# A change to a kernel

A Trainium2 kernel in raw Bass. Each change is traced through the code before it is run; then its result is given, and at the end why.

## The inputs

From the reference program:

~~~python
kernel_name = 'mk_macaron_d2_jaxref_r8_69f16f'
~~~

The reference program's inputs, by name, type and shape:

~~~text
L0_attn_x: float32 [16, 256, 128]
L0_attn_w_qkv: float32 [384, 128]
L0_attn_w_proj: float32 [128, 128]
L0_ffn_W_r: float32 [128, 128]
L0_ffn_W_k: float32 [128, 128]
L0_ffn_W_v: float32 [128, 128]
L0_ffn_mu_r: float32 [128]
L0_ffn_mu_k: float32 [128]
L1_attn_Wq: float32 [128, 128]
L1_attn_bq: float32 [128]
L1_attn_Wk: float32 [128, 128]
L1_attn_Wv: float32 [128, 128]
L1_attn_bv: float32 [128]
L1_attn_Wo: float32 [128, 128]
L1_attn_bo: float32 [128]
L1_attn_lna_w: float32 [128]
L1_attn_lnb_w: float32 [128]
L1_attn_lnc_w: float32 [8]
L1_attn_lnd_w: float32 [8]
L1_attn_lq_w: float32 [8, 8]
L1_attn_lq_b: float32 [8]
L1_attn_lk_w: float32 [8, 8]
L1_attn_lk_b: float32 [8]
L1_attn_lv_w: float32 [8, 8]
L1_attn_lv_b: float32 [8]
L1_attn_threshold: float32 []
L1_attn_temp_base: float32 []
L1_attn_factor: float32 []
L1_ffn_Wr: float32 [128, 8]
L1_ffn_br: float32 [8]
L1_ffn_W1: float32 [8, 128, 256]
L1_ffn_b1: float32 [8, 256]
L1_ffn_W2: float32 [8, 256, 128]
L1_ffn_b2: float32 [8, 128]
~~~

## The kernel

This version passes the check below. Parts that the changes do not touch are left out, as marked.

~~~python
from contextlib import ExitStack
import numpy as np
import concourse.bass as bass
from concourse import mybir
F32 = mybir.dt.float32
BF16 = mybir.dt.bfloat16
I32 = mybir.dt.int32
ALU = mybir.AluOpType
ACT = mybir.ActivationFunctionType
AX = mybir.AxisListType
P = 128
B, T, C = 16, 256, 128
H, HD = 16, 8
# ... lines 14 to 28 left out
ND = FIRST + AHEAD + 1
# ... lines 30 to 35 left out
MIN_SIZE, MAX_ITER = 64, 3
# ... lines 37 to 43 left out
SAFE = 60.0
SC = HD ** -0.25
INV_SQRT = HD ** -0.5
# ... lines 47 to 56 left out
W_Q0, W_K0, W_V0, W_P0, W_R, W_K, W_V, W_Q1, W_O1, W_K1, W_V1 = range(11)
def macaron_kernel(nc, a, out):
    ctx = ExitStack()
    with ctx:
# ... lines 61 to 82 left out
        def sem(name):
            if name not in made:
                made[name] = ctx.enter_context(nc.semaphore(name))
            return made[name]
# ... lines 87 to 94 left out
        vp_all = sb("vp_all", [P, B, NT * C])
        w_t = sb("w_t", [P, 11, C])
# ... lines 97 to 103 left out
        MU_R, MU_K, LNA, LNB, BV, THR, TMP, FAC = range(8)
        rows = sb("rows", [P, 7, C])
        R_BQ, R_BO, R_LQ, R_LK, R_LV, R_LNC, R_LND = range(7)
        per_head = sb("per_head", [P, 5, HD])
        v_bias = sb("v_bias", [P, C])
        br_row = sb("br_row", [P, EXP])
        head_w = sb("head_w", [P, 3, HD])
        block_w = sb("block_w", [P, 3, C])
        block_mask = sb("block_mask", [P, H, HD])
        bv_rep = sb("bv_rep", [P, P])
        ident = sb("ident", [P, P])
        ident_b = sb("ident_b", [P, P], BF16)
        ones = sb("ones", [P, P])
# ... lines 117 to 158 left out
        hvar = sb("hvar", [P, GT * H])
# ... lines 160 to 165 left out
        ml = sb("ml", [P, NT, 2, H])
        ml32 = sb("ml32", [2 * H, T])
        ml_rest = sb("ml_rest", [2 * H, T])
# ... lines 169 to 174 stand in the diff
        s_du = sb("s_du", [P, NT, H])
        s_den = sb("s_den", [P, NT, H])
        s_rec = sb("s_rec", [P, NT, H])
# ... lines 178 to 180 left out
        o_prev = sb("o_prev", [P, NT * C])
# ... lines 182 to 186 left out
        DIFF, LIM, DONE, KEEP, CW, UP, DN, GUP, GDN, T0, T1, NW, BND = range(13)
        temps = sb("temps", [P, 5, MAX_ITER])
        TEMP, T_POS, T_SAFE, T_LN, Q_SC = range(5)
        ctl_i = sb("ctl_i", [P, 2], I32)
        path = sb("path", [P, 1], I32)
# ... lines 192 to 246 left out
        ps_q = pb("ps_q", [P, 2, 512])
        ps_k = pb("ps_k", [P, 2, 512])
        ps_o = pb("ps_o", [P, 2, 512])
        ps_m = pb("ps_m", [P, 2, 512])
        MIX_BANK = [ps_m[:, 0, :], ps_o[:, 1, :], ps_k[:, 1, :], ps_o[:, 0, :]]
# ... lines 252 to 266 left out
        def col(j):
            return cols[:, j:j + 1]
        def c1(j):
            return ctl[:, j:j + 1]
# ... lines 271 to 322 left out
        def redo_causal(eng, general):
            eng.wait_ge(sem("setup_vector"), 5)
# ... lines 325 to 374 left out
        def late_keys(it, b):
            if it or not isinstance(b, int):
                return []
            return [(g, b - 3 * i) for i, g in enumerate(range(KEYS_LATE + 1, NG)) if 0 <= b - 3 * i <= 4]
        def any_path(eng, fast, general):
            eng.wait_ge(sem("path_ready"), 1)
            with eng.If(eng.value_load(path[0:1, 0:1], min_val=0, max_val=1) > 0):
# ... lines 382 to 386 left out
        def _(sp):
            def load(lot, dst, src):
                sp.dma_start(dst, src).then_inc(sem(lot), 16)
                LOTS[lot] = LOTS.get(lot, 0) + 16
            def load_x(lot, b0, b1):
                load(lot, x[:, b0:b1, :].rearrange("p b (t c) -> p (b t) c", c=C),
                     a["L0_attn_x"].rearrange("b (t p) c -> p (b t) c", p=P)[:, b0 * NT:b1 * NT, :])
            load("weights_in_max_in", w_nat[:, 0:3, :], a["L0_attn_w_qkv"].rearrange("(s o) c -> o s c", s=3))
            load_x("weights_in_max_in", 0, 1)
            for j, name in ((4, "L0_ffn_W_r"), (5, "L0_ffn_W_k"), (6, "L0_ffn_W_v"), (3, "L0_attn_w_proj"),
                            (7, "L1_attn_Wq"), (8, "L1_attn_Wo")):
                load("weights_in_max_in", w_nat[:, j, :], a[name])
            for j, name in ((MU_R, "L0_ffn_mu_r"), (MU_K, "L0_ffn_mu_k"), (LNA, "L1_attn_lna_w")):
                load("weights_in_max_in", col(j), a[name].rearrange("(p o) -> p o", o=1))
            load_x("near_x_in_stored", 1, 4)
            for j, name in enumerate(("L1_attn_lq_w", "L1_attn_lk_w", "L1_attn_lv_w")):
                load("vectors_in_max_out", head_w[:, j, :], bass.AP(a[name].tensor, 0, [[0, H], [HD, HD], [1, HD]]))
# ... lines 404 to 411 stand in the diff
            for j, name in ((THR, "L1_attn_threshold"), (TMP, "L1_attn_temp_base"), (FAC, "L1_attn_factor")):
                load("vectors_in_max_out", col(j), on_all(a[name], [[1, 1]]))
            for j, name in ((R_BQ, "L1_attn_bq"), (R_BO, "L1_attn_bo")):
                load("vectors_in_max_out", rows[:, j, :], on_all(a[name], [[1, C]]))
            load("vectors_in_max_out", br_row[:, :], on_all(a["L1_ffn_br"], [[1, EXP]]))
            load("vectors_in_max_out", wr[:, :], a["L1_ffn_Wr"])
            load("vectors_in_max_out", b2[:, :], a["L1_ffn_b2"])
            load_x("far_x_in_window_in", 4, B)
            sp.wait_ge(sem("consts"), MASK_CONSTS)
            load("loaded", w1[:, :, :], a["L1_ffn_W1"].rearrange("e h f -> h e f"))
            load("loaded", w2[:, :, :], a["L1_ffn_W2"].rearrange("e (t p) h -> p (e t) h", p=P))
# ... lines 423 to 425 left out
            def general_rows():
                sp.wait_ge(sem("fast_scores"), B * HP)
                for p in range(2):
                    sp.dma_start(k_st[p][ROW_WIN:ROWS_P2, :, :],
                                 k_const[ROW_WIN:ROWS_P2, :].unsqueeze(1).broadcast_to([ROWS_P2 - ROW_WIN, H, T]))\
                        .then_inc(sem("operands_in"), 16)
                    sp.dma_start(q_st[p][ROW_WIN:ROW_WIN + 1, :, :],
                                 ones_b[0:1, :].unsqueeze(1).broadcast_to([1, H, T])).then_inc(sem("operands_in"), 16)
# ... lines 434 to 470 left out
            def max_rows(n, p):
                sp.wait_ge(sem("ml_rest"), n * 2 + 2)
                hold()
                sp.dma_start(bass.AP(scr_m.tensor, p * 3 * 2 * H * T, [[T, 2 * H], [2 * H * T, 3], [1, T]]),
                             ml_parts[:, :, :]).then_inc(sem("vectors_in_max_out"), 16)
                sp.wait_ge(sem("vectors_in_max_out"), n * 16 + 16 + LOTS["vectors_in_max_out"])
# ... lines 477 to 480 left out
            def key_parts(g, src=parts):
                sp.wait_ge(sem("K_parts"), g + 1)
                for u in range(GB):
                    for j, n in enumerate(PARTS):
                        sp.dma_start(scr_x[g * GB + u].rearrange("(i c t) -> c i t", c=C, t=T)[:, 3 * j:3 * j + n, :],
                                     src[:, u, j, :].unsqueeze(1).broadcast_to([P, n, T])).then_inc(sem("K_out"), 16)
# ... lines 487 to 536 left out
            def causal_operands(f, p, half):
# ... lines 538 to 541 left out
                for j, n in enumerate(PARTS):
                    sp.dma_start(scr_x[f].rearrange("(i c t) -> c i t", c=C, t=T)[:, 3 * j:3 * j + n, :],
                                 parts[:, 1, j, :].unsqueeze(1).broadcast_to([P, n, T])).then_inc(sem("k_parts_out"), 16)
# ... lines 545 to 572 left out
            for i in range(NC):
                sp.dma_start(slots_in[i].rearrange("(i p) c -> p i c", p=P),
                             blank.unsqueeze(1).broadcast_to([P, QUADS * QT, C])).then_inc(sem("near_x_in_stored"), 16)
# ... lines 576 to 633 left out
        def _(pool):
            done = [0]
            def const(ins):
                ins.then_inc(sem("consts"), 1)
# ... lines 638 to 719 left out
            def causal_last_parts(f):
                pool.wait_ge(sem("part_mid"), f + 1)
                pool.tensor_tensor(parts[:, :, 2, :], rest[:, :, :], parts[:, :, 1, :], ALU.subtract)\
                    .then_inc(sem("parts_ready"), 1)
            def causal_values(n, p):
                if not isinstance(n, int) or n >= 2:
# ... lines 726 to 738 left out
            def causal_round(n, p, half):
                first, second, after = within(n, 0, B - 4), within(n, 2, B), within(n, 0, B - 2)
                parts_next = within(n, 1, B - 2)
                causal_keep(n, 0)
                if first:
                    mix_step(mix1(n + 3), norm1(n + 3))
                causal_keep(n, 1)
# ... lines 746 to 757 stand in the diff
                if first:
                    mix_add(mix1(n + 3), n + 3)
                causal_keep(n, 5)
# ... lines 761 to 781 left out
            causal_last_parts(0)
# ... lines 783 to 788 left out
            causal_last_parts(1)
# ... lines 790 to 938 left out
        def _(act):
# ... lines 940 to 943 left out
            def rsqrt(pre, n, per, var, tmp, res, scale=1.0):
                act.wait_ge(named(pre, "_mom"), (n * per + per) * (2 if per > 1 else 1))
                act.activation(tmp, var, ACT.Ln, scale=scale, bias=EPS).then_inc(named(pre, "_rstd"), 1)
                act.wait_ge(named(pre, "_rstd"), before(pre, "_rstd") + n * 2 + 1)
                act.activation(res, tmp, ACT.Exp, scale=-0.5).then_inc(named(pre, "_rstd"), 1)
            def token_norm(l, mv, lnv, rstd):
                rsqrt("T", l, NT, mv[:, 0:NT, 1], lnv[:, 0:NT], rstd[:, 0:NT])
            def ffn_tokens(i, l, bank):
# ... lines 952 to 954 left out
                copy(y_t[:, 1:T + 1], MIX_BANK[bank][:, 0:T]).then_inc(sem("T_ytc"), 1)
            def ffn_hidden(i, bank):
# ... lines 957 to 962 left out
                act.activation(rec[:, :], r, ACT.Relu, scale=-1.0).then_inc(sem("F_ln"), 1)
                act.wait_ge(sem("F_ln"), i * 3 + 1)
                act.activation(er[:, :], er[:, :], ACT.Exp, scale=-1.0).then_inc(sem("F_ln"), 1)
                act.wait_ge(sem("F_ln"), i * 3 + 2)
                act.activation(er[:, :], er[:, :], ACT.Ln, bias=1.0).then_inc(sem("F_ln"), 1)
            def ffn_sigmoid(i):
                act.wait_ge(sem("F_sum"), i + 1)
                act.activation(rec[:, :], er[:, :], ACT.Exp, scale=-1.0).then_inc(sem("F_rec"), 1)
# ... lines 971 to 980 left out
            def causal_front(n, l):
# ... lines 982 to 985 left out
                copy(qk32[:, 0, :], ps_m[:, 1, 0:T], INV_SQRT).then_inc(sem("qk32"), 1)
# ... lines 987 to 996 left out
            def maxima(n, causal):
                if causal:
                    act.wait_ge(sem("ml_m"), n + 1)
                    act.activation(ml[:, :, 1, :], ml[:, :, 0, :], ACT.Exp, bias=-CLIP).then_inc(sem("ml_l"), 1)
# ... lines 1001 to 1025 left out
            def causal_parts(f):
                act.wait_ge(sem("G_qk"), f + 1)
                copy(qk32[:, 0, :], ps_m[:, 0, 0:T], INV_SQRT).then_inc(sem("qk32"), 1)
# ... lines 1029 to 1033 left out
            def causal_values(f):
                act.wait_ge(sem("G_v"), f + 1)
                if not isinstance(f, int) or f >= 1:
                    act.wait_ge(sem("fast_v"), f)
                copy(v_tok[:, :, :, :].rearrange("p t h d -> p (t h d)"), ps_m[:, 0, 0:T]).then_inc(sem("G_vc"), 1)
            def causal_exps(n, hp):
# ... lines 1040 to 1043 left out
                act.activation(e_buf[g % 2][:, hp * 2 % HG:hp * 2 % HG + 2, 0:3 * P], ps_k[:, :, 0:3 * P],
                               ACT.Exp, bias=SHIFT).then_inc(sem("fast_exp"), 1)
# ... lines 1046 to 1049 left out
            def max_exps(n):
                act.wait_ge(sem("row_maxima"), n + 1)
                act.activation(emax[:, :, :, :], rmax[:, :, :, :], ACT.Exp, bias=SHIFT).then_inc(sem("max_exps"), 1)
            def value_sums(n):
                act.wait_ge(sem("v_sums"), n + 1)
                copy(vs[:, :, :, :].rearrange("p s h d -> p (s h d)"), ps_m[:, 1, 0:3 * P]).then_inc(sem("v_sums_c"), 1)
# ... lines 1056 to 1061 stand in the diff
                if before:
                    max_exps(n - 1)
                if first:
                    ffn_tokens(mix1(n + 3), norm1(n + 3), 0)
                if before:
                    evacuate_heads(n - 1)
                causal_exps(n, 1)
                causal_exps(n, 2)
# ... lines 1070 to 1075 stand in the diff
                    ffn_sigmoid(mix1(n + 3))
                if ahead:
                    token_norm(norm2(n + 2), mv, lnv, rstd)
                causal_exps(n, 4)
                if isinstance(n, int) and n == B - 2:
                    mix_norm(0)
# ... lines 1082 to 1087 stand in the diff
                    ffn_hidden(mix2(n - 2), 1)
                causal_exps(n, 6)
                if isinstance(n, int) and n == B - 2:
                    mix_tokens(0, 0)
                if isinstance(n, int) and n == B - 1:
# ... lines 1093 to 1111 left out
            def mix_logits(m, pre="M"):
                act.wait_ge(named(pre, "_lmax"), before(pre, "_lmax") + turn(m) + 1)
                to = lexp_s[part((m - ND) // 2)][:, m % 2 * GT:m % 2 * GT + GT, :] if chosen(m) else lexp[:, 0:GT, :]
                act.activation(to, eq_[:, :, 0, :], ACT.Exp).then_inc(named(pre, "_lexp"), 1)
# ... lines 1116 to 1195 left out
            def pair_exps(n, hp):
# ... lines 1197 to 1200 left out
                act.activation(e_buf[g % 2][:, hp * 2 % HG:hp * 2 % HG + 2, :], (ps_q, ps_k)[hp % 2][:, :, :],
                               ACT.Exp).then_inc(sem("fast_exp"), 1)
# ... lines 1203 to 1256 left out
            for k in range(3):
                act.wait_ge(sem("setup_tensor"), k + 1)
                for j in range(4 * k, min(4 * k + 4, 9)):
# ... lines 1260 to 1264 left out
                    if j == W_Q1:
                        last = act.activation(dst, src, ACT.Copy, scale=col(LNA))
                    else:
                        last = copy(dst, src)
                last.then_inc(sem("setup_scalar"), 1)
# ... lines 1270 to 1292 left out
            ffn_sigmoid(mix1(2))
            token_norm(norm1(3), mv, lnv, rstd)
            causal_parts(1)
# ... lines 1296 to 1309 stand in the diff
            ffn_tokens(mix2(B - 2), norm3(B - 2), 1)
            ffn_hidden(mix2(B - 2), 1)
            ffn_sigmoid(mix2(B - 2))
# ... lines 1313 to 1391 left out
        def _(pe):
# ... lines 1393 to 1400 left out
            def ffn_hidden(i, bank):
# ... lines 1402 to 1406 left out
                mm(bank[:, 0:T], w_t[:, W_K, :], xk[:, :], start=True, stop=True).then_inc(sem("F_rk"), 1)
# ... lines 1408 to 1418 left out
            def causal_front(n, l):
# ... lines 1420 to 1422 left out
                mm(ps_m[:, 1, T:2 * T], w_t[:, W_K0, :], z_t[:, 0:T], start=True, stop=True).then_inc(sem("G_qk"), 1)
# ... lines 1424 to 1427 left out
            def queries_keys(f):
                pe.wait_ge(sem("T_ytc"), norm2(f) + 1)
                mm(ps_m[:, 0, 0:T], w_t[:, W_Q0, :], z_t[:, 0:T], start=True, stop=True)
                mm(ps_m[:, 0, T:2 * T], w_t[:, W_K0, :], z_t[:, 0:T], start=True, stop=True).then_inc(sem("G_qk"), 1)
# ... lines 1432 to 1512 left out
            def value_sums(n, p):
# ... lines 1514 to 1517 left out
                mm(ps_m[:, 1, 0:P], ones[:, :], v1, start=False, stop=True)
                mm(ps_m[:, 1, P:2 * P], behind[:, :], v1, start=True, stop=True)
                mm(ps_m[:, 1, 2 * P:3 * P], ones[:, :], v0, start=True, stop=False)
                mm(ps_m[:, 1, 2 * P:3 * P], ones[:, :], v1, start=False, stop=True).then_inc(sem("v_sums"), 1)
            def causal_round(n, p, half):
                before, first, second, ahead = within(n, 1, B), within(n, 0, B - 4), within(n, 2, B), within(n, 0, B - 3)
                b = n - 1
                for hp in range(HP):
# ... lines 1526 to 1533 left out
                    elif hp == 1:
                        if isinstance(n, int) and n == B - 1:
# ... lines 1536 to 1542 left out
                    elif hp == 3:
                        if second:
                            if within(n, 3, B):
                                pe.wait_ge(sem("F_gated"), mix2(n - 3) + 1)
                            tokens_t("T", norm3(n - 2), y_b, MIX_BANK[1], NT)
                        if first:
# ... lines 1549 to 1554 stand in the diff
                        if before:
                            causal_project(b)
                        if ahead:
# ... lines 1558 to 1570 left out
                    elif hp == 7:
                        if ahead:
                            values_front(n + 2)
                        if isinstance(n, int) and n == B - 2:
# ... lines 1575 to 1580 stand in the diff
                    last = tr(ps_m[:, 0, t * P:(t + 1) * P], o_prev[:, t * P:(t + 1) * P])
                last.then_inc(sem("query_t"), 1)
                pe.wait_ge(sem("query_tc"), f + 1)
                for t in range(NT):
                    last = mm(ps_m[:, 1, t * P:(t + 1) * P], o_t[:, t * P:(t + 1) * P], block_w[:, 0, :],
# ... lines 1586 to 1591 left out
            def maxima_scores(n, p, causal):
                pe.wait_ge(sem("operands_in"), n * 64 + 128)
                q, k = q_st[p], k_st[p]
                for h in range(H):
                    pe.wait_ge(sem("max_done"), n * H + h + 1)
                    o = ps_q[:, h % 2, :]
# ... lines 1598 to 1885 left out
            def change_sum(it, bank):
                pe.wait_ge(sem("d_total"), it + 1)
                mm(ps_m[:, bank, 0:1], ones[:, :], dtot[:, :], start=True, stop=True).then_inc(sem("d_sum"), 1)
# ... lines 1889 to 1996 left out
            for k in range(3):
                for j in range(4 * k, min(4 * k + 4, 9)):
                    last = tr(SQUARES[k][:, (j % 4) * P:(j % 4 + 1) * P], w_nat[:, j, :])
                last.then_inc(sem("setup_tensor"), 1)
# ... lines 2001 to 2004 left out
            pe.wait_ge(sem("setup_scalar"), 3)
            tokens_t("T", norm1(0), y, MIX_BANK[2], NT)
            ffn_hidden(mix1(0), 2)
            tokens_t("T", norm1(1), y, MIX_BANK[3], NT)
# ... lines 2009 to 2013 left out
            tokens_t("T", norm1(2), y, MIX_BANK[2], NT)
# ... lines 2015 to 2018 left out
            pe.wait_ge(sem("vectors_in_max_out"), LOTS["vectors_in_max_out"])
            tr(ps_m[:, 1, 256:256 + EXP * NF], b1_nat[:, :], EXP * NF).then_inc(sem("setup_tensor"), 1)
            pe.wait_ge(sem("setup_vector"), 1)
            for j in range(3):
                last = tr(ps_k[:, 0, j * P:(j + 1) * P], e_buf[0][:, j, 0:P])
            last.then_inc(sem("setup_tensor"), 1)
            pe.wait_ge(sem("G_vc"), 2)
            tokens_t("T", norm2(1), y, ps_m[:, 0, :], NT)
# ... lines 2027 to 2039 stand in the diff
            pe.wait_ge(sem("F_gated"), mix2(B - 3) + 1)
            tokens_t("T", norm3(B - 2), y_b, MIX_BANK[1], NT)
# ... lines 2042 to 2046 left out
            pe.wait_ge(sem("setup_vector"), 4)
            mm(ps_m[:, 0, 0:1], ones[:, :], safe[:, 0:1], start=True, stop=True).then_inc(sem("setup_tensor"), 1)
            pe.wait_ge(sem("F_gated"), mix2(B - 2) + 1)
            tokens_t("T", norm3(B - 1), y_b, MIX_BANK[1], NT)
# ... lines 2051 to 2068 left out
            def positions(c):
                pe.wait_ge(sem("M_step"), STEP_AT["rank", ND + c * 2 + 1] + 7)
                w = CT * EXP
                to, mine = ps_m[:, 1, :], sel[part(c)]
# ... lines 2073 to 2101 left out
            def tile_out(c, i, e):
# ... lines 2103 to 2106 left out
                to = ps_o[:, k % 2, t * P:(t + 1) * P]
# ... lines 2108 to 2174 left out
        def _(dve):
            tt, ts, stt, red = dve.tensor_tensor, dve.tensor_scalar, dve.scalar_tensor_tensor, dve.tensor_reduce
            class Steps:
                def __init__(self, name, base, per):
                    self.sem, self.base, self.per, self.k = sem(name), base, per, 0
                def __call__(self, ins):
                    ins.then_inc(self.sem, 1)
# ... lines 2182 to 2208 left out
            def mix_inputs(i):
                dve.wait_ge(sem("F_dy"), i + 1)
                stt(xr[:, :], dy[:, :], col(MU_R), y_t[:, 0:T], ALU.mult, ALU.add).then_inc(sem("F_mix"), 1)
                stt(xk[:, :], dy[:, :], col(MU_K), y_t[:, 0:T], ALU.mult, ALU.add).then_inc(sem("F_mix"), 1)
            def mix_gated(i, bank):
# ... lines 2214 to 2216 left out
                stt(gated[:, :], MIX_BANK[bank][:, 0:T], 0.5, rec[:, :], ALU.mult, ALU.mult).then_inc(sem("F_gated"), 1)
# ... lines 2218 to 2265 left out
            def causal_normalise(b):
# ... lines 2267 to 2269 left out
                s(tt(corr[:, :, :, :], s_du[:, :, :].unsqueeze(3).broadcast_to([P, NT, H, HD]),
                     vs[:, 2, :, :].unsqueeze(1).broadcast_to([P, NT, H, HD]), ALU.mult))
# ... lines 2272 to 2275 left out
                tt(o_tok[:, :, :, :], corr[:, :, :, :], s_rec[:, :, :].unsqueeze(3).broadcast_to([P, NT, H, HD]),
# ... lines 2277 to 2294 left out
            def back_norm(b):
                dve.wait_ge(sem("A_x"), b + 1)
                hold()
# ... lines 2298 to 2307 stand in the diff
                if within(n, B - 2, B - 2) and isinstance(n, int):
                    dve.wait_ge(sem("F_x"), mix2(GB - 1) + 1 + 1)
# ... lines 2310 to 2323 stand in the diff
                    mix_norm(0, 0, "M", y2)
                row_maxima(n, 4)
                if isinstance(n, int) and n == B - 1:
                    mix_ranks(0)
                if second:
                    mix_inputs(mix2(n - 2))
                if first:
# ... lines 2331 to 2336 stand in the diff
                if isinstance(n, int) and n == 0:
                    dve.wait_ge(sem("far_x_in_window_in"), LOTS["far_x_in_window_in"])
                if within(n, 0, B - 5):
                    front_norm(n + 4)
                row_maxima(n, 6)
                if isinstance(n, int) and n == B - 1:
# ... lines 2343 to 2354 stand in the diff
                    o = ps_q[:, h % 2, :]
                    if causal:
                        red(nmax[:, 1, h:h + 1], o[:, 0:2 * P], AX.X, ALU.max, negate=True)
                        last = red(nmax[:, 0, h:h + 1], o[:, 2 * P:3 * P], AX.X, ALU.max, negate=True)
                    else:
                        last = red(ml[:, :, 0, h], o.rearrange("p (t k) -> p t k", t=NT), AX.X, ALU.max, negate=True)
# ... lines 2361 to 2364 left out
            def clamps(n):
                for hp in range(H // 2):
# ... lines 2367 to 2371 left out
                    stt(e[:, :, 0:P], e[:, :, 0:P], 1.0, lo[:, :, P:T], ALU.min, ALU.max)
                    stt(e[:, :, P:3 * P], e[:, :, P:3 * P], 1.0, lo[:, :, :], ALU.min, ALU.max)\
                        .then_inc(sem("clamp_done"), 1)
            def causal_back(n, b):
# ... lines 2376 to 2384 left out
                s(stt(s_sum[:, 0, :], low, float(P), s_sum[:, 0, :], ALU.mult, ALU.add))
# ... lines 2386 to 2404 left out
                dve.nop().then_inc(sem("A_o"), 1)
# ... lines 2406 to 2500 left out
            def key_keys(g):
# ... lines 2502 to 2508 left out
                red(hvar[:, :], heads(sqr, GT), AX.X, ALU.add).then_inc(sem("K_mom"), 1)
# ... lines 2510 to 2515 left out
            def normalise_heads(done, step, g, steps, tiles_, weights, scale=None, to=nrm):
# ... lines 2517 to 2521 left out
                per = weights.rearrange("p (h d) -> p h d", h=H)
# ... lines 2523 to 2529 left out
            def key_heads(g):
                normalise_heads("K_rstd", "K_step", g, 2, GT, rows[:, R_LND, :]).then_inc(sem("K_nrm"), 1)
            def mixture(g, u, base, keys, fronts=False, more=None):
# ... lines 2533 to 2606 left out
                to = dense_group(base, g)
# ... lines 2608 to 2614 left out
            def query_deviations(f, src):
# ... lines 2616 to 2621 left out
                red(hvar[:, 0:NT * H], heads(sqr, NT), AX.X, ALU.add).then_inc(sem("query_mom"), 1)
            def focus_front(f, p, b, it):
# ... lines 2624 to 2627 left out
                dve.tensor_copy(o_prev[:, :], qcur[:, b, :]).then_inc(sem("query_tok"), 1)
# ... lines 2629 to 2637 left out
            def focus_back(n, f, b, it):
# ... lines 2639 to 2653 left out
                if it == 0:
                    hold()
                    red(dsum[:, bass.ds(b, 1)], ot, AX.X, ALU.add, apply_absolute_value=True).then_inc(sem("d_part"), 1)
# ... lines 2657 to 2659 left out
                elif it == 1:
                    tt(o_prev[:, :], ot, heads_out[:, b, :], ALU.subtract).then_inc(sem("d_diff"), 1)
# ... lines 2662 to 2668 left out
                else:
                    ts(o_prev[:, :], heads_out[:, b, :], c1(DONE), None, ALU.mult).then_inc(sem("d_diff"), 1)
                    dve.wait_ge(sem("d_diff"), B * 2 + b + 1)
                    stt(ot, ot, c1(KEEP), o_prev[:, :], ALU.mult, ALU.add).then_inc(sem("O_o"), 1)
# ... lines 2673 to 2698 left out
            def normalise(n, it):
                dve.wait_ge(sem("fast_q_new"), n + B if it < MAX_ITER - 1 else (MAX_ITER - 1) * B + B)
# ... lines 2701 to 2710 left out
            def change(n, b, it):
# ... lines 2712 to 2717 left out
                elif it == 1:
                    tt(o_prev[:, :], ot, heads_out[:, b, :], ALU.subtract).then_inc(sem("d_diff"), 1)
# ... lines 2720 to 2723 left out
                else:
                    ts(o_prev[:, :], heads_out[:, b, :], c1(DONE), None, ALU.mult).then_inc(sem("d_diff"), 1)
                    dve.wait_ge(sem("d_diff"), B + b + 1)
                    stt(ot, ot, c1(KEEP), o_prev[:, :], ALU.mult, ALU.add).then_inc(sem("O_o"), 1)
# ... lines 2728 to 2734 left out
            def fast_focus():
# ... lines 2736 to 2738 left out
                for it in range(MAX_ITER):
# ... lines 2740 to 2803 left out
                    else:
# ... lines 2805 to 2807 left out
                        control(it, 1, True)
            def general_focus():
# ... lines 2810 to 2822 left out
                for it in range(MAX_ITER):
# ... lines 2824 to 2831 left out
                    if it < MAX_ITER - 1:
                        width_steps()
                        changes()
                        control(it, 0, False)
                mix_stats(FIRST, 0)
# ... lines 2837 to 2865 stand in the diff
                link(dve.tensor_copy(c1(dst), ctl_i[:, 0:1]))
                link(tt(c1(T1), c1(dst), c1(T0), ALU.is_gt))
                link(tt(c1(dst), c1(dst), c1(T1), ALU.subtract))
            def width_steps():
                floor(UP, UP_WIN)
                floor(DN, DOWN_WIN)
                link(tt(c1(UP), c1(UP), c1(CW), ALU.subtract))
                link(tt(c1(DN), c1(DN), c1(CW), ALU.subtract))
                link(ts(c1(T0), c1(CW), float(MIN_SIZE), None, ALU.is_gt))
                link(tt(c1(DN), c1(DN), c1(T0), ALU.mult))
            def changes():
                link(red(dtot[:, :], dsum[:, :], AX.X, ALU.add))
                dve.nop().then_inc(sem("d_total"), 1)
            def control(it, bank, fast):
                dve.wait_ge(sem("d_sum"), it + 1)
                link(ts(c1(DIFF), ps_m[:, bank, 0:1], 1.0 / (B * T * C), None, ALU.mult))
                link(ts(c1(GUP), c1(DIFF), UP_DIFF, None, ALU.is_gt))
                link(ts(c1(GDN), c1(DIFF), DOWN_DIFF, None, ALU.is_lt))
                link(ts(c1(NW), c1(UP), c1(GUP), c1(CW), ALU.mult, ALU.add))
                link(ts(c1(NW), c1(DN), c1(GDN), c1(NW), ALU.mult, ALU.add))
                link(ts(c1(CW), c1(NW), float(MIN_SIZE), float(T), ALU.max, ALU.min))
                if fast:
                    link(ts(in_win[:, :], pos_col[:, :], c1(CW), None, ALU.is_lt))
                    dve.nop().then_inc(sem("window_ready"), 1)
                else:
                    link(ts(win_row[:, :], pos_row[:, :], c1(CW), MASKED, ALU.is_ge, ALU.mult))
                    dve.nop().then_inc(sem("window_ready"), 1)
                    link(ts(in_win[:, :], pos_col[:, :], c1(CW), None, ALU.is_lt))
                if it:
                    link(ts(c1(LIM), c1(DIFF), col(FAC), col(THR), ALU.mult, ALU.add))
                    link(tt(c1(DONE), c1(DIFF), c1(LIM), ALU.is_lt))
# ... lines 2897 to 2919 left out
            dve.wait_ge(sem("vectors_in_max_out"), LOTS["vectors_in_max_out"])
            for j in range(3):
                link(tt(e_buf[0][:, j, 0:P].rearrange("p (h d) -> p h d", h=H), block_mask[:, :, :],
                        head_w[:, j, :].unsqueeze(1).broadcast_to([P, H, HD]), ALU.mult))
            dve.nop().then_inc(sem("setup_vector"), 1)
# ... lines 2925 to 2929 left out
            link(dve.tensor_copy(rows[:, R_LQ:R_LND + 1, :].rearrange("p j (h d) -> p j h d", h=H),
                                 per_head[:, :, :].unsqueeze(2).broadcast_to([P, 5, H, HD])))
            dve.wait_ge(sem("setup_tensor"), 5)
            for j in range(3):
                link(ts(block_w[:, j, :], ps_k[:, 0, j * P:(j + 1) * P], SC if j == 1 else 1.0, None, ALU.mult))
# ... lines 2935 to 2951 stand in the diff
            dve.sem_inc(sem("fast_o_read"), 1)
            causal_steps(dve, causal_round)
            back_normed(B - 2)
# ... lines 2955 to 2959 left out
            link(red(safe[:, 1:2], top[:, :], AX.X, ALU.max))
            link(ts(safe[:, 0:1], safe[:, 1:2], MAX_SAFE, None, ALU.is_le))
            link(tt(corr2[:, :, :].rearrange("p h d -> p (h d)"), w_t[:, W_V0, :], w_t[:, W_V0, :], ALU.mult))
            link(red(safe[:, 2:3], corr2[:, :, :].rearrange("p h d -> p (h d)"), AX.X, ALU.add))
            link(ts(safe[:, 3:4], safe[:, 2:3], V_SAFE, None, ALU.is_le))
            link(tt(safe[:, 0:1], safe[:, 0:1], safe[:, 3:4], ALU.mult))
            link(red(safe[:, 1:2], bottom[:, :], AX.X, ALU.min))
            link(ts(safe[:, 2:3], safe[:, 1:2], -MAX_SAFE, None, ALU.is_ge))
            link(tt(safe[:, 0:1], safe[:, 0:1], safe[:, 2:3], ALU.mult))
            dve.nop().then_inc(sem("setup_vector"), 1)
            causal_add(B - 1)
            back_norm(B - 1)
            dve.wait_ge(sem("setup_tensor"), 8)
            link(ts(c1(T0), ps_m[:, 0, 0:1], float(P) - 0.5, None, ALU.is_lt))
            link(dve.tensor_copy(redo[:, :], c1(T0)))
            dve.nop().then_inc(sem("setup_vector"), 1)
# ... lines 2976 to 2995 left out
            def tile_experts(c):
# ... lines 2997 to 3024 left out
                ts(expert[c], owner[own], float(EXP - 1), None, ALU.min).then_inc(sem("D_slots"), 1)
                s.end()
            def slot_numbers(c):
# ... lines 3028 to 3039 left out
                dve.nop().then_inc(sem("D_slots"), 1)
# ... lines 3041 to 3074 left out
            def collect(c, w):
                j = c * (CT // 2) + w
                dve.wait_ge(sem(f"back_{w}"), c * 64 + 64)
                for k in range(2):
                    for t in range(2 * w, 2 * w + 2):
                        row = of_group(chosen_group(ND + c * 2 + t // GT))(t % GT)
# ... lines 3081 to 3083 left out
                if w % 2:
                    dve.nop().then_inc(sem("M_x"), 1)
# ... lines 3086 to 3193 left out
~~~

## The check

Each version is built for the chip and then run in the instruction-level simulator with its race detector on. The run must end, and the outputs must be finite and agree with the reference within bounds. A version can fail by a data race, a semaphore race, a deadlock, NaN or inf, wrong values, a read of memory that it has not written, or a refusal by the build. The simulator fills memory that was never written with NaN and refuses most reads of bytes that still belong to an earlier tile.

## Change 1, to the kernel above

~~~diff
--- before.py
+++ after.py
@@ -169,6 +169,7 @@
         ml_parts = sb("ml_parts", [2 * H, 3, T], BF16)
         e_buf = [sb(f"e_buf{g}", [P, HG, 2 * T]) for g in range(2)]
         w_nat = e_buf[1].rearrange("p a (b c) -> p (a b) c", c=C)
+        w_focus = vp_all[:, B - 1, :].rearrange("p (a c) -> p a c", c=C)
         o_sb = sb("o_sb", [P, H // HG, T])
         s_sum = sb("s_sum", [P, NT, H])
         s_u = sb("s_u", [P, NT, H])
@@ -404,8 +405,8 @@
             for j, name in ((R_LQ, "L1_attn_lq_b"), (R_LK, "L1_attn_lk_b"), (R_LV, "L1_attn_lv_b"),
                             (R_LNC, "L1_attn_lnc_w"), (R_LND, "L1_attn_lnd_w")):
                 load("vectors_in_max_out", per_head[:, j - R_LQ, :], on_all(a[name], [[1, HD]]))
-            for j, name in ((9, "L1_attn_Wk"), (10, "L1_attn_Wv")):
-                load("vectors_in_max_out", w_nat[:, j, :], a[name])
+            for j, name in enumerate(("L1_attn_Wk", "L1_attn_Wv")):
+                load("vectors_in_max_out", w_focus[:, j, :], a[name])
             load("vectors_in_max_out", b1_nat[:, :], a["L1_ffn_b1"].rearrange("e (t p) -> (e t) p", p=P))
             for j, name in ((LNB, "L1_attn_lnb_w"), (BV, "L1_attn_bv")):
                 load("vectors_in_max_out", col(j), a[name].rearrange("(p o) -> p o", o=1))
@@ -746,12 +747,12 @@
                 if parts_next:
                     causal_parts(n + 1)
                 causal_keep(n, 2)
+                if parts_next:
+                    causal_last_parts(n + 1)
                 if first:
                     mix_square(mix1(n + 3))
                     mix_gate(mix1(n + 3))
                 causal_keep(n, 3)
-                if parts_next:
-                    causal_last_parts(n + 1)
                 if second:
                     mix_step(mix2(n - 2), norm3(n - 2))
                 causal_keep(n, 4)
@@ -1056,6 +1057,17 @@
             def causal_out(b):
                 act.wait_ge(sem("A_ott"), b + 1)
                 copy(o_t[:, :], ps_m[:, 1, 0:T]).then_inc(sem("A_otc"), 1)
+            def focus_weights():
+                act.wait_ge(sem("setup_tensor"), 6)
+                for j, w in enumerate((W_K1, W_V1)):
+                    last = act.activation(w_t[:, w, :], MIX_BANK[1][:, j * P:(j + 1) * P], ACT.Copy, scale=col(LNB))
+                last.then_inc(sem("setup_scalar"), 1)
+            def query_scales():
+                act.wait_ge(sem("setup_vector"), 3)
+                act.activation(temps[:, T_LN, :], temps[:, T_SAFE, :], ACT.Ln).then_inc(sem("setup_scalar"), 1)
+                act.wait_ge(sem("setup_scalar"), 6)
+                act.activation(temps[:, Q_SC, :], temps[:, T_LN, :], ACT.Exp, scale=-0.5)\
+                    .then_inc(sem("setup_scalar"), 1)
             def causal_round(n, p, half):
                 before, first, second, ahead = within(n, 1, B), within(n, 0, B - 4), within(n, 2, B), within(n, 0, B - 3)
                 causal_exps(n, 0)
@@ -1070,6 +1082,8 @@
                 if first:
                     ffn_hidden(mix1(n + 3), 0)
                 causal_exps(n, 3)
+                if isinstance(n, int) and n == 1:
+                    query_scales()
                 if second:
                     ffn_tokens(mix2(n - 2), norm3(n - 2), 1)
                 if first:
@@ -1082,6 +1096,8 @@
                 if before:
                     causal_out(n - 1)
                 causal_exps(n, 5)
+                if isinstance(n, int) and n == 0:
+                    focus_weights()
                 if ahead:
                     normed_tokens(n + 2)
                 if second:
@@ -1296,14 +1312,6 @@
             causal_values(1)
             act.wait_ge(sem("setup_tensor"), 4)
             copy(b1_t[:, :], ps_m[:, 1, 256:256 + EXP * NF]).then_inc(sem("setup_scalar"), 1)
-            act.wait_ge(sem("setup_tensor"), 6)
-            act.activation(w_t[:, W_K1, :], ps_q[:, 0, 0:P], ACT.Copy, scale=col(LNB))
-            act.activation(w_t[:, W_V1, :], ps_q[:, 0, P:2 * P], ACT.Copy, scale=col(LNB))\
-                .then_inc(sem("setup_scalar"), 1)
-            act.wait_ge(sem("setup_vector"), 3)
-            act.activation(temps[:, T_LN, :], temps[:, T_SAFE, :], ACT.Ln).then_inc(sem("setup_scalar"), 1)
-            act.wait_ge(sem("setup_scalar"), 6)
-            act.activation(temps[:, Q_SC, :], temps[:, T_LN, :], ACT.Exp, scale=-0.5).then_inc(sem("setup_scalar"), 1)
             causal_steps(act, causal_round)
             max_exps(B - 1)
             evacuate_heads(B - 1)
@@ -1549,6 +1557,8 @@
                             ffn_out(mix1(n + 3), 0)
                     elif hp == 4:
                         causal_values(n, p, 1)
+                        if isinstance(n, int) and n == 0:
+                            focus_weights()
                         if before:
                             causal_out(b)
                     elif hp == 5:
@@ -1575,6 +1585,14 @@
                             pe.wait_ge(sem("loaded"), n_loads)
                             mix_tokens(0, "M", y2)
                         value_sums(n, p)
+            def focus_weights():
+                pe.wait_ge(sem("setup_vector"), 2)
+                to = MIX_BANK[1]
+                mm(to[:, 0:P], w_focus[:, 0, :], block_w[:, 1, :], start=True, stop=True)
+                mm(to[:, P:2 * P], w_focus[:, 1, :], block_w[:, 2, :], start=True, stop=True)\
+                    .then_inc(sem("setup_tensor"), 1)
+                mm(to[:, 2 * P:3 * P], bv_rep[:, :], block_w[:, 2, :], start=True, stop=True)\
+                    .then_inc(sem("setup_tensor"), 1)
             def focus_front(f):
                 pe.wait_ge(sem("query_tok"), f + 1)
                 for t in range(NT):
@@ -2027,13 +2045,7 @@
             ffn_out(mix1(2), 2)
             queries_keys(1)
             values_front(1)
-            pe.wait_ge(sem("setup_vector"), 2)
-            mm(ps_q[:, 0, 0:P], w_nat[:, 9, :], block_w[:, 1, :], start=True, stop=True)
-            mm(ps_q[:, 0, P:2 * P], w_nat[:, 10, :], block_w[:, 2, :], start=True, stop=True)\
-                .then_inc(sem("setup_tensor"), 1)
-            mm(ps_q[:, 1, 0:P], bv_rep[:, :], block_w[:, 2, :], start=True, stop=True)\
-                .then_inc(sem("setup_tensor"), 1)
-            pe.wait_ge(sem("setup_scalar"), 5)
+            pe.wait_ge(sem("setup_scalar"), 4)
             pe.wait_ge(sem("F_gated"), mix1(2) + 1)
             causal_steps(pe, causal_round)
             causal_values(B - 1, 1, NGV - 1)
@@ -2298,10 +2310,68 @@
                 ln_stats("T", norm3(b), of_x(b), NT, st_k, mv_k)
             def back_normed(b):
                 ln_apply("T", norm3(b), of_x(b), of(y_b), NT, mv_k, rstd_k)
+            step_at = [0]
+            def link(ins):
+                ins.then_inc(sem("control"), 1)
+                step_at[0] += 1
+                dve.wait_ge(sem("control"), step_at[0])
+            def centre(row):
+                per = row.rearrange("p (h d) -> p h d", h=H)
+                link(red(hvar[:, 0:H], per, AX.X, ALU.add))
+                link(stt(per, hvar[:, 0:H].unsqueeze(2).broadcast_to([P, H, HD]), -1.0 / HD, per, ALU.mult, ALU.add))
+            def bias_rows():
+                link(ts(rows[:, R_BQ, :], rows[:, R_BQ, :], SC, None, ALU.mult))
+                link(ts(bv_rep[:, :], ones[:, :], col(BV), None, ALU.mult))
+                dve.nop().then_inc(sem("setup_vector"), 1)
+            def value_bias():
+                dve.wait_ge(sem("setup_tensor"), 7)
+                link(tt(v_bias[:, :], MIX_BANK[1][:, 2 * P:3 * P], rows[:, R_LV, :], ALU.add))
+                link(dve.memset(c1(CW), float(max(min(T, 256), MIN_SIZE))))
+            def temperatures():
+                link(dve.tensor_copy(temps[:, TEMP, 0:1], col(TMP)))
+                for j in range(1, MAX_ITER):
+                    link(ts(temps[:, TEMP, j:j + 1], temps[:, TEMP, j - 1:j], 0.005, None, ALU.add))
+                link(ts(temps[:, T_POS, :], temps[:, TEMP, :], 0.0, None, ALU.is_gt))
+                link(tt(temps[:, T_SAFE, :], temps[:, TEMP, :], temps[:, T_POS, :], ALU.mult))
+                link(ts(temps[:, T_POS, :], temps[:, T_POS, :], -1.0, 1.0, ALU.mult, ALU.add))
+                link(tt(temps[:, T_SAFE, :], temps[:, T_SAFE, :], temps[:, T_POS, :], ALU.add))
+                dve.nop().then_inc(sem("setup_vector"), 1)
+            def query_scales():
+                dve.wait_ge(sem("setup_scalar"), 7)
+                link(ts(temps[:, Q_SC, :], temps[:, Q_SC, :], INV_SQRT, None, ALU.mult))
+                link(red(c1(T0), temps[:, Q_SC, :], AX.X, ALU.max))
+                link(tt(o_prev[:, 0:C], rows[:, R_LNC, :], rows[:, R_LND, :], ALU.mult))
+            def path_choice():
+                link(red(c1(T1), o_prev[:, 0:C], AX.X, ALU.max, apply_absolute_value=True))
+                link(ts(c1(BND), c1(T0), c1(T1), float(HD), ALU.mult, ALU.mult))
+                link(ts(c1(BND), c1(BND), SAFE, None, ALU.is_le))
+                link(dve.tensor_copy(path[:, :], c1(BND)))
+                dve.nop().then_inc(sem("path_ready"), 1)
+            def focus_setup(n, hp):
+                if not isinstance(n, int):
+                    return
+                if (n, hp) == (0, 0):
+                    centre(block_w[:, 1, :])
+                if (n, hp) == (0, 1):
+                    centre(block_w[:, 0, :])
+                if (n, hp) == (0, 2):
+                    bias_rows()
+                if (n, hp) == (0, 3):
+                    centre(rows[:, R_LQ, :])
+                    centre(rows[:, R_LK, :])
+                if (n, hp) == (0, 6):
+                    value_bias()
+                if (n, hp) == (1, 0):
+                    temperatures()
+                if (n, hp) == (1, 4):
+                    query_scales()
+                if (n, hp) == (1, 7):
+                    path_choice()
             def causal_round(n, p, half):
                 before, first, second, ahead = within(n, 1, B), within(n, 0, B - 4), within(n, 2, B), within(n, 0, B - 3)
                 b = n - 1
                 row_maxima(n, 0)
+                focus_setup(n, 0)
                 if second:
                     back_normed(n - 2)
                 row_maxima(n, 1)
@@ -2310,14 +2380,17 @@
                     mix_stats(0, 0)
                 if first:
                     mix_inputs(mix1(n + 3))
+                focus_setup(n, 1)
                 if before:
                     causal_sums(b)
                 row_maxima(n, 2)
+                focus_setup(n, 2)
                 if before:
                     causal_weights(b)
                 if ahead:
                     middle_norm(n + 2)
                 row_maxima(n, 3)
+                focus_setup(n, 3)
                 if before:
                     causal_normalise(b)
                 if isinstance(n, int) and n == B - 2:
@@ -2331,6 +2404,7 @@
                     mix_gated(mix1(n + 3), 0)
                 if ahead:
                     middle_normed(n + 2, norm1(n + 3) if first else norm2(n + 1))
+                focus_setup(n, 4)
                 row_maxima(n, 5)
                 if before:
                     causal_add(b)
@@ -2343,12 +2417,14 @@
                     mix_gates(0, 0)
                 if before:
                     back_norm(b)
+                focus_setup(n, 6)
                 row_maxima(n, 7)
                 all_maxima(n)
                 if second:
                     mix_gated(mix2(n - 2), 1)
                 if within(n, 0, B - 5):
                     front_normed(n + 4)
+                focus_setup(n, 7)
             def maxima(n, causal):
                 for h in range(H):
                     dve.wait_ge(sem("q_scores"), n * H + h + 1)
@@ -2837,29 +2913,6 @@
                 mix_norm(FIRST, 0)
                 mix_ranks(FIRST)
                 mix_gates(FIRST, 0)
-            step_at = [0]
-            def link(ins):
-                ins.then_inc(sem("control"), 1)
-                step_at[0] += 1
-                dve.wait_ge(sem("control"), step_at[0])
-            def temperatures():
-                link(dve.tensor_copy(temps[:, TEMP, 0:1], col(TMP)))
-                for j in range(1, MAX_ITER):
-                    link(ts(temps[:, TEMP, j:j + 1], temps[:, TEMP, j - 1:j], 0.005, None, ALU.add))
-                link(ts(temps[:, T_POS, :], temps[:, TEMP, :], 0.0, None, ALU.is_gt))
-                link(tt(temps[:, T_SAFE, :], temps[:, TEMP, :], temps[:, T_POS, :], ALU.mult))
-                link(ts(temps[:, T_POS, :], temps[:, T_POS, :], -1.0, 1.0, ALU.mult, ALU.add))
-                link(tt(temps[:, T_SAFE, :], temps[:, T_SAFE, :], temps[:, T_POS, :], ALU.add))
-                dve.nop().then_inc(sem("setup_vector"), 1)
-                dve.wait_ge(sem("setup_scalar"), 7)
-                link(ts(temps[:, Q_SC, :], temps[:, Q_SC, :], INV_SQRT, None, ALU.mult))
-                link(red(c1(T0), temps[:, Q_SC, :], AX.X, ALU.max))
-                link(tt(o_prev[:, 0:C], rows[:, R_LNC, :], rows[:, R_LND, :], ALU.mult))
-                link(red(c1(T1), o_prev[:, 0:C], AX.X, ALU.max, apply_absolute_value=True))
-                link(ts(c1(BND), c1(T0), c1(T1), float(HD), ALU.mult, ALU.mult))
-                link(ts(c1(BND), c1(BND), SAFE, None, ALU.is_le))
-                link(dve.tensor_copy(path[:, :], c1(BND)))
-                dve.nop().then_inc(sem("path_ready"), 1)
             def floor(dst, scale):
                 link(ts(c1(T0), c1(CW), float(np.float32(scale)), None, ALU.mult))
                 link(dve.tensor_copy(ctl_i[:, 0:1], c1(T0)))
@@ -2935,17 +2988,6 @@
             mix_gated(mix1(2), 2)
             front_norm(3)
             front_normed(3)
-            for row in (block_w[:, 0, :], block_w[:, 1, :], rows[:, R_LQ, :], rows[:, R_LK, :]):
-                per = row.rearrange("p (h d) -> p h d", h=H)
-                link(red(hvar[:, 0:H], per, AX.X, ALU.add))
-                link(stt(per, hvar[:, 0:H].unsqueeze(2).broadcast_to([P, H, HD]), -1.0 / HD, per, ALU.mult, ALU.add))
-            link(ts(rows[:, R_BQ, :], rows[:, R_BQ, :], SC, None, ALU.mult))
-            link(ts(bv_rep[:, :], ones[:, :], col(BV), None, ALU.mult))
-            dve.nop().then_inc(sem("setup_vector"), 1)
-            dve.wait_ge(sem("setup_tensor"), 7)
-            link(tt(v_bias[:, :], ps_q[:, 1, 0:P], rows[:, R_LV, :], ALU.add))
-            link(dve.memset(c1(CW), float(max(min(T, 256), MIN_SIZE))))
-            temperatures()
             link(ts(low_behind[:, :], pos_col[:, :], -LOW, LOW * (T - 1), ALU.mult, ALU.add))
             dve.sem_inc(sem("row_max"), 1)
             dve.sem_inc(sem("fast_o_t"), 1)
~~~

### Trace

1. Hunks in order.
- `w_focus` is added, a view of `vp_all[:, B - 1, :]`.
- SP loads Wk and Wv into `w_focus` instead of `w_nat[:, 9:11]`, on the same semaphore.
- Pool moves `causal_last_parts(n + 1)` ahead of `mix_square`/`mix_gate`.
- ACT gains `focus_weights` (round 0, after exps 5) and `query_scales` (round 1, after exps 3). Its setup versions go.
- PE gains `focus_weights` at round 0, hp 4. It writes `MIX_BANK[1]` = `ps_o[:, 1, :]` instead of two `ps_q` banks. The setup block goes, and the wait becomes `setup_scalar` 4 instead of 5.
- DVE moves centring, `bias_rows`, `value_bias`, `temperatures`, `query_scales` and `path_choice` into rounds 0 and 1.

2. The new view. `vp_all` is `[P, B, NT * C]`. With T=256 and P=128, NT is 2, so one row holds 256 floats, which is exactly (a=2, c=128). Indices 0 and 1 are in range, and each source is [128,128]. No SBUF is added. The loads keep `vectors_in_max_out`, and two of them still add 32, so `LOTS` and the base in `max_rows` are unchanged. PE executes `pe.wait_ge(sem("vectors_in_max_out"), LOTS[...])` in setup, before the rounds, so the matmul operands have landed. Could anything else write row 15 before round 0, hp 4? The writers of `vp_all` are left out. No printed line writes it in setup or in the early rounds.

3. Why the old location would fail: `w_nat` is `e_buf[1]`, and `causal_exps` writes `e_buf[g % 2]` within round 0. Weights read as late as hp 4 could meet those writes, and moving them to `vp_all` removes that conflict. Remaining uses of `w_nat` stop at j=8 (`min(4 * k + 4, 9)`), so no reader of slots 9 and 10 is left behind.

4. `setup_vector` counts. The first nop gives 1. `bias_rows` at (0, 2) gives 2, `temperatures` at (1, 0) gives 3, the safe block after the rounds gives 4 and the redo block gives 5. The waits for 2 (PE hp 4), 3 (ACT round 1), 4 (PE tail) and 5 (redo) meet the same increments as before, all from DVE in program order.

5. `setup_tensor` counts. Squares give 1 to 3, b1 gives 4, the `block_w` transposes give 5, `focus_weights` gives 6 and 7, and the tail gives 8. `setup_scalar`: three from squares, 4 from `b1_t`, 5 from `focus_weights`, 6 and 7 from `query_scales`. Inside the latter, `act.wait_ge(sem("setup_scalar"), 6)` is met by its own Ln, because 5 was issued in round 0 on the same ACT queue. PE's changed wait for 4 covers `b1_t`, the last setup evacuation still listed there.

6. Can this form a cycle? PE at (0, hp 4) needs DVE past `row_maxima(0, 2)`, which needs earlier scores. ACT after exps 5 needs PE hp 4. DVE at (0, 6) needs `setup_tensor` 7, also from hp 4. ACT after (1, exps 3) needs DVE (1, 0), and DVE (1, 4) needs that ACT step. Each wait points to an earlier place in the round, so no cycle appears.

7. Are rounds 0 and 1 both traced with integer n? `focus_setup` returns for a non-integer. `second = within(n, 2, B)` and `within(n, 3, B)` need a fixed truth value within a dynamic body, which suggests that 0 and 1 are unrolled. `causal_steps` itself is left out. The `link` counter is static, and no new `link` falls in a dynamic body.

8. Operands on DVE. `block_w[:, 1]` is centred at (0, 0), before `setup_vector` 2. `bv_rep` is written at (0, 2), before the same increment. `block_w[:, 0]` and the rows LQ and LK are centred in round 0, while the printed use of `block_w[:, 0]` (`focus_front`) comes later. `hvar`'s printed users are the later key and query steps. `o_prev[:, 0:C]` and T0 are written at (1, 4) and read at (1, 7). The printed DVE calls between them are `causal_add`, `back_norm`, maxima and front norm. Their printed lines touch neither buffer, and `o_prev`'s printed writers are the focus steps. `link` waits after each instruction, so the same-engine read-after-write the Trainium skill warns about is ordered.

9. `ps_o[:, 1, :]` in round 0. Other round users of `MIX_BANK[1]` are under `second`, which starts at n=2 (`tokens_t("T", norm3(n - 2), y_b, MIX_BANK[1], NT)` at hp 3). That chain holds the bank from hp 3 through `mix_gated(mix2(n - 2), 1)` at the round's end. `causal_values(n, p, 1)` at hp 4 therefore cannot be using that bank in such rounds. In rounds 0 and 1 the bank is free. By round 2 ACT and DVE have moved far beyond their reads.

10. The new same-bank sharing. The first two matmuls release ACT at 6, while a third matmul still writes columns 2P:3P of the same bank. Previously it wrote another bank. The Trainium skill's PSUM page says accesses by two engines to one bank and quadrant collide even at disjoint columns. Can ACT read that early? ACT's read follows `causal_exps(n, 5)`, whose input is `ps_k[:, :, 0:3P]`, the same two banks at every hp. PE can refill those only after exps 4. If PE issues hp 5's scores after hp 4's tasks, as the `for hp` loop shape indicates, finished hp 5 scores imply the third matmul is finished: the tensor engine page says matmuls complete in program order. The exact score lines are left out.

11. DVE against ACT on that bank. `value_bias` reads 2P:3P after `setup_tensor` 7 and after `row_maxima(0, 6)`; ACT reads 0:2P after exps 5. No printed semaphore joins these two reads. Both are reads of disjoint columns, so no data hazard exists, but as a bank conflict the pair stays possible. In time, ACT's two 128-column copies follow exps 5 at once, while DVE must first wait for hp 6's scores and reduce them. Overlap is unlikely, yet this is not closed by an increment.

12. Pool order. `causal_last_parts(n + 1)` waits for `part_mid`. Could that need `mix_gate`, now behind it? `causal_parts(n + 1)` still precedes it on Pool. ACT's printed round has no `parts_next` step between `ffn_hidden` and `ffn_sigmoid`. The key and query copies for n+1 belong to the previous round's front. The producer of `part_mid` is left out, but nothing printed ties it to `mix_gate`.

13. `path_ready` now rises at (1, 7). `any_path` waits for it before reading `path`, and its printed forms belong to the focus stage. W_K1 and W_V1 are written by ACT in round 0. Their users in the key groups come after many later ACT-fed PE waits.

14. Weighing: counts, shapes, load order and progress all close. The riskiest access is the shared `MIX_BANK[1]`. PE against ACT is closed by the wait behind `causal_exps(n, 5)` if scores precede tasks, and the ACT and DVE reads remain as a modest bank-conflict risk. The forecast is a pass, with a bank conflict as the likeliest failure.

Verdict before the run: it passes the check (chance of passing: 70 in 100).

### Result

The version failed with a data race.

~~~text
PsumBankConflict: PSUM bank conflict (core 0): DVE READ(ps_o) and the earlier Activation READ(ps_o) both use PSUM bank 5, partitions 0-31, and nothing orders them: the earlier instruction is Activation instruction #70 and engine DVE is only synchronized with Activation instructions through #67.
Prior Instruction I-3682 : ACT Activation out=[dt.float32@w_t_set+1280:[[1408, 128], [1, 128]]] in=[dt.float32@ps_o_set+640:[[1024, 128], [1, 128]], 0, dt.float32@cols_set+3:[[8, 128], [1, 1]], 0] func=ActivationFunctionType.Copy  update:S[setup_scalar]++1
Current Instruction I-21297 : DVE TensorTensor wait:S[setup_tensor]>=7 out=[dt.float32@v_bias_set:[[128, 128], [1, 128]]] in=[dt.float32@ps_o_set+768:[[1024, 128], [1, 128]], dt.float32@rows_set+512:[[896, 128], [1, 128]]] op=AluOpType.add  update:S[control]++1
~~~

## Trying a fix

Step 11 found it: DVE's `value_bias` read, I-21297, waits only for `setup_tensor` 7, while ACT I-3682, instruction #70, reads bank 5. DVE is synchronized with ACT only through #67. That second copy raises `setup_scalar` to 5, the count DVE must await.

~~~diff
--- before.py
+++ after.py
@@ -2326,4 +2326,5 @@
             def value_bias():
                 dve.wait_ge(sem("setup_tensor"), 7)
+                dve.wait_ge(sem("setup_scalar"), 5)
                 link(tt(v_bias[:, :], MIX_BANK[1][:, 2 * P:3 * P], rows[:, R_LV, :], ALU.add))
                 link(dve.memset(c1(CW), float(max(min(T, 256), MIN_SIZE))))
~~~

Count 5 comes from ACT's last read of the bank, so both reads are ordered. ACT needs only exps 5 and `setup_tensor` 6 for it, so the wait at (0, 6) closes no printed cycle. Increment 6 needs `setup_vector` 3, which DVE raises later, so the new wait is not raced. What remains is a hidden fault in later rounds, likely around the moved `causal_last_parts` or the reuse of `vp_all`; a pass is likelier. Chance of passing: 82 in 100.

The patched version passed the check.

The run confirms that waiting for `setup_scalar` 5 orders the two reads; the patched version was not run on a chip. The patch cures the fault and keeps the whole change. It gives up only the freedom of `value_bias`, and the DVE work behind it, to run beside ACT's copies. ACT's wait for `setup_tensor` 6 still rests on the left-out score lines for its order after the third matmul; waiting for 7 would state that order.

## Why change 1 failed

The deciding rule is in the message and on the Trainium skill's PSUM page: two engines may not access one bank and quadrant at the same time, reads against reads included, even at disjoint columns.

In the passing kernel the same two reads used `ps_q[:, 0, ...]` and `ps_q[:, 1, 0:P]`, different banks, so they needed no order between them.

On a chip, an overlap would raise `PSUM_COLLISION` and could return wrong data, by the same page; whether these reads overlap in time there was not run.

The trace in hindsight. Step 11 reached the very pair and then discounted it. It wrote "No printed semaphore joins these two reads" and "Overlap is unlikely", and step 14 called this "a modest bank-conflict risk". The check looks for an ordering, not for likely timing, and the result counts this unordered pair as a data race. DVE's first printed wait on `setup_scalar`, which ACT's second copy raises, was `dve.wait_ge(sem("setup_scalar"), 7)` in round 1, after the read.

Step 11's "no data hazard exists" also understates it: the PSUM page that step 10 relied on reports wrong data from colliding reads at disjoint columns.

Step 10's suspicion, ACT at 6 against the third matmul, was closed only conditionally, by a chain through `ps_k` scores whose lines are left out. Neither run reported it, and the patched version keeps that wait at 6.

To carry over. When a change puts accesses by two engines, reads included, into one PSUM bank and quadrant, look for a semaphore wait, or a chain of them, that orders the two accesses with each other. Disjoint columns, a shared producer and probable timing do not order them.
